# A change to a kernel

A Trainium2 kernel in Tile for eight cores. Each change is traced through the code before it is run; then its result is given, and at the end why.

## The inputs

From the reference program:

~~~python
kernel_name = 'mk_flamingo_gated_d1_seqx_r2_40905b'
~~~

The reference program's inputs, by name, type and shape, before any split over the cores:

~~~text
x: bfloat16 [4, 2048, 512]
ctx_1024: bfloat16 [4, 154, 512]
g_xattn: bfloat16 [1]
g_ffn: bfloat16 [1]
L0_xattn_Wq: bfloat16 [512, 512]
L0_xattn_Wk: bfloat16 [512, 512]
L0_xattn_Wv: bfloat16 [512, 512]
L0_xattn_Wo: bfloat16 [512, 512]
L0_ffn_W_r: bfloat16 [512, 512]
L0_ffn_W_k: bfloat16 [512, 512]
L0_ffn_W_v: bfloat16 [512, 512]
L0_ffn_mu_r: bfloat16 [512]
L0_ffn_mu_k: bfloat16 [512]
~~~

## The kernel

This version passes the check below.

~~~python
from contextlib import ExitStack
from functools import partial
import concourse.masks as masks
from concourse import mybir
from concourse.libnrt import ArmIdentity
from concourse.kernels.custom_comms.operand import get_peer_info
F = mybir.ActivationFunctionType
A = mybir.AluOpType
BF = mybir.dt.bfloat16
F32 = mybir.dt.float32
PE = mybir.EngineType.PE
ACT = mybir.EngineType.Activation
DVE = mybir.EngineType.DVE
POOL = mybir.EngineType.Pool
SP = mybir.EngineType.SP
T = 1024
D = 512
CTX = 154
REM = CTX - 128
H = 16
SCALE = 32 ** -0.5
GROUPS = [[5], [6, 7], [0, 1], [2, 3], [4]]
LIMIT = 75.0
ALL = [list(range(8))]
ORDER = """
    wu wu wu wu wu wu wu wu wu wu wu wu wu wu wu wu wu l4 wu wu wu wu wu l5 wu wu wu wu wu G4 wu G5 wu H4 wu H5 wu
    p4 wu wu wu wu wu p5 n4 gp0 n5 cu t4 gr0 cd ct l6 f4' gp1 l7 ml t5 G6 cc' f5' G7 H6 gr1 p6 tg kp0 H7 p7 n6 kp1
    kt0 n7 t6 kt1 t7 l3 U0 kb q4a f7' f6 gk0 l2 U1 kn0 q4ae' q6a Lk mu l1 mub G3 G2 q6b G1 H3 H2 q6ae' gk1 H1 l0
    kn1 s13 Lv p2 q6be' es0 s10 es1 x13 p3 vb G0 n2 va p1 vbe x10 t2' s12 H0 bad p0 s11 n3 x12 cnt n1 q4b Lr n0
    vae x11 s14 er q4be t0 x14 t1 fvs t3 s16 f3 s17 x16 A06 f0 f1 A05 R06 A04 x17 s19 R05 q2a R04 x19 s15 q2ae s18
    x15 q0a x18 q0b q0ae' A15 q0be' A14 R15 s00 s01 R14 x00 A17 B5' A07 q2b x01 R07 B4' R17 s03 q2be' s02 B7' A16
    x03 O5 R16 x02 B6' s07 X5 O4 x07 M5 s06 S5 X4 s05 O7 x06 V5 M4 P5 S4' x05 s04 N5 X7 O6 E5' x04 V4 M7 P4 S7'
    s09 X6 s08 x09 A00 V7 N4 P7 A01 M6 R00 A02 x08 E4 N7 A03 R01 F4 PF A10 R03 S6 E7 d0' R10 A13 F7 A11 R13 B0
    m00' R11 A12 C0 V6 B3 m10 B1' O0 P6 j00 C3 j10 N6 O3 R02 E6' R12 k5 X0 B2' X3 O1 a5 M0 hs S0 M3 b5' r5 d1 S3
    V0 X1 m01' v5 h5 m11 M1 V3 O2 j11 S1 u5 P3 k7 V1 j01 ent N3 r7 X2 a7 w5 E3 M2 b7' h7 r6 F3' S2 P1 d4 z5 v7 N1
    h6 m14 V2 j14 P2 E1 u7 k6 F1 m04' N2 w7 E2 a6 k4 z7 j04 F2' b6' r4 d3 halo a4 m13 b4 m03' v6 h4 j13 v4 u6 w6
    z6 k3 j03 hc u4 P0 r3 a3 N0 w4 z4 E0 b3' h3 k2 F0' d2 v3 a2 m12 m02' b2 r2 j12 u3 v2 h2 w3 z3 j02 k0 u2 w2 z2
    r0 a0 b0' k1 h0 v0 a1 b1' r1 u0 w0 z0 vx1 vy1 h1 ux1 uy1 wx1 wy1 zx1 zy1
"""
def input_shard_spec():
    return {
        "x": (("core_a", "core_b"), "hbm", None),
        "ctx_1024": (("core_a", "core_b"), None, None),
    }
def kernel(tc, ins, outs):
    nc = tc.nc
    out = outs[0][:, :, :].rearrange("b (h i p) d -> p (b h) i d", h=2, p=128)
    with (
        tc.sbuf_pool(name="const", bufs=1) as cp,
        tc.sbuf_pool(name="work", bufs=2) as wp,
        tc.psum_pool(name="psB", bufs=4) as pb,
    ):
        ctx_a = cp.tile([128, D], BF, name="ctx_a")
        ctx_b = cp.tile([REM, D], BF, name="ctx_b")
        x = cp.tile([128, 8, D], BF, name="x")
        xin = ins["x"][0, :, :].rearrange("(i p) d -> p i d", p=128)
        def wt_load(key, name):
            w = cp.tile([128, 4, D], BF, name=name)
            nc.sync.dma_start_transpose(out=w[:], in_=ins[key][:, :])
            return w
        mu_b = cp.tile([128, 2, 4], BF, name="mu_b")
        g_b = cp.tile([128, 2], BF, name="g_b")
        nc.sync.dma_start(out=x[:, 4, :], in_=xin[:, 4, :])
        nc.scalar.dma_start(out=x[:, 5, :], in_=xin[:, 5, :])
        wq_t = wt_load("L0_xattn_Wq", "wq_t")
        nc.scalar.dma_start(out=ctx_a[:], in_=ins["ctx_1024"][0, 0:128, :])
        nc.scalar.dma_start(out=ctx_b[:], in_=ins["ctx_1024"][0, 128:CTX, :])
        nc.sync.dma_start(out=x[:, 6, :], in_=xin[:, 6, :])
        nc.sync.dma_start(out=x[:, 7, :], in_=xin[:, 7, :])
        wk_t = wt_load("L0_xattn_Wk", "wk_t")
        nc.sync.dma_start(out=x[:, 0:4, :], in_=xin[:, 0:4, :])
        wv_t = wt_load("L0_xattn_Wv", "wv_t")
        with nc.allow_non_contiguous_dma(reason="small vectors"):
            nc.scalar.dma_start(out=g_b[:, 0:1], in_=ins["g_xattn"][:].unsqueeze(0).to_broadcast([128, 1]))
            nc.scalar.dma_start(out=g_b[:, 1:2], in_=ins["g_ffn"][:].unsqueeze(0).to_broadcast([128, 1]))
        wo_t = wt_load("L0_xattn_Wo", "wo_t")
        fk_t, fr_t, fv_t = (cp.tile([128, 4, D], BF, name=n) for n in ("fk_t", "fr_t", "fv_t"))
        def mu_load(alt):
            with nc.allow_non_contiguous_dma(reason="small vectors"):
                nc.scalar.dma_start(out=mu_b[:, 0, :], in_=ins["L0_ffn_mu_r"][:].rearrange("(a p) -> p a", p=128))
                nc.scalar.dma_start(out=mu_b[:, 1, :], in_=ins["L0_ffn_mu_k"][:].rearrange("(a p) -> p a", p=128))
        def ffn_load(w, key, alt):
            nc.sync.dma_start_transpose(out=w[:], in_=ins[key][:, :])
        ident = cp.tile([128, 128], BF, name="ident")
        masks.make_identity(nc, ident[:])
        ctx_t = cp.tile([128, 4, CTX], BF, name="ctx_t")
        kt = cp.tile([128, 4, CTX], BF, name="kt")
        kb = cp.tile([128, 4, 128], BF, name="kb")
        vm = cp.tile([128, H, 33], BF, name="vm")
        vr = cp.tile([128, 4, 4, 33], BF, name="vr")
        ones = cp.tile([128, 128], BF, name="ones")
        diag = cp.tile([128, 128], BF, name="diag")
        heads = cp.tile([128, 4], BF, name="heads")
        mhalf = cp.tile([128, 1], F32, name="mhalf")
        nc.vector.memset(mhalf[:], -0.5)
        escale = cp.tile([128, 3], F32, name="escale")
        unsafe = cp.tile([128, 1], F32, name="unsafe")
        unsafes = cp.tile([128, 8, 1], F32, name="unsafes")
        flag = cp.tile([128, 1], mybir.dt.int32, name="flag")
        mu1 = cp.tile([128, 2, 4, 256], BF, name="mu1")
        tg = cp.tile([128, 2], F32, name="tg")
        tgh = cp.tile([128, 1], F32, name="tgh")
        nc.gpsimd.memset(kb[:], 0.0)
        nc.gpsimd.memset(vm[:, :, 32:33], 1.0)
        nc.gpsimd.memset(vr[:], 0.0)
        nc.vector.memset(ones[:], 1.0)
        nc.vector.memset(diag[:], 0.0)
        nc.vector.memset(heads[:], 0.0)
        for i in range(4):
            nc.gpsimd.memset(vr[32 * i : 32 * i + REM, :, i, 32:33], 1.0)
            nc.vector.memset(diag[32 * i : 32 * i + 32, 32 * i : 32 * i + 32], 1.0)
            nc.vector.memset(heads[32 * i : 32 * i + 32, i : i + 1], 1.0)
        st = {}
        def copy(alt, engines):
            return (nc.scalar.copy, nc.vector.tensor_copy)[(engines == "va") ^ alt]
        def warm(alt):
            if "wu" not in st:
                st["wu"] = pa.tile([128, 2, 512], F32, name="wu", tag="A")
            nc.tensor.matmul(st["wu"][:, 0, 0:128], lhsT=ones[:], rhs=ones[:], start=True, stop=True)
        def ctx_main(alt):
            pt = st["ct"] = pb.tile([128, 4, 128], BF, name="tr", tag="B")
            for c in range(4):
                nc.tensor.transpose(pt[:, c, :], ctx_a[:, c * 128 : c * 128 + 128], ident[:])
        def ctx_main_copy(alt):
            copy(alt, "av")(ctx_t[:, :, 0:128], st["ct"][:])
        def ctx_rest(alt):
            pt = st["cu"] = pb.tile([128, 4, 32], BF, name="tr", tag="B")
            for c in range(4):
                nc.tensor.transpose(pt[:, c, 0:REM], ctx_b[:, c * 128 : c * 128 + 128], ident[0:REM, 0:REM])
        def ctx_rest_copy(alt):
            copy(alt, "av")(ctx_t[:, :, 128:CTX], st["cu"][:, :, 0:REM])
        def keys(a, alt):
            kp = st["kp", a] = pb.tile([128, 2, 256], F32, name="kp", tag="B")
            for g in range(2):
                for c in range(4):
                    k = (2 * a + g) * 128
                    nc.tensor.matmul(kp[:, g, 0:CTX], lhsT=wk_t[:, c, k : k + 128], rhs=ctx_t[:, c, :], start=(c == 0), stop=(c == 3))
        def keys_copy(a, alt):
            copy(alt, "av")(kt[:, 2 * a : 2 * a + 2, :], st["kp", a][:, :, 0:CTX])
        def keys_rest(alt):
            for i in range(4):
                s = slice(32 * i, 32 * i + 32)
                nc.gpsimd.tensor_copy(kb[s, :, 32 * i : 32 * i + REM], kt[s, :, 128:CTX])
        gram = cp.tile([128, 4, 128], BF, name="gram")
        gk = cp.tile([128, 4, CTX], BF, name="gk")
        top = cp.tile([128, 5], F32, name="top")
        bad = cp.tile([128, 1], BF, name="bad")
        BOUND = LIMIT * LIMIT / 16.0
        def gram_mm(a, alt):
            gp = st["gp", a] = pb.tile([128, 2, 128], F32, name="gp", tag="B")
            for g in range(2):
                for c in range(4):
                    w = wq_t[:, c, (2 * a + g) * 128 : (2 * a + g) * 128 + 128]
                    nc.tensor.matmul(gp[:, g, :], lhsT=w, rhs=w, start=(c == 0), stop=(c == 3))
        def gram_mask(a, alt):
            nc.vector.tensor_tensor(gram[:, 2 * a : 2 * a + 2, :], st["gp", a][:], diag[:].unsqueeze(1).to_broadcast([128, 2, 128]), op=A.mult)
        def gram_keys(a, alt):
            u = st["U", a] = pb.tile([128, 2, 256], F32, name="u", tag="B")
            for g in range(2):
                nc.tensor.matmul(u[:, g, 0:CTX], lhsT=gram[:, 2 * a + g, :], rhs=kt[:, 2 * a + g, :], start=True, stop=True)
        def keys_gram(a, alt):
            s = slice(2 * a, 2 * a + 2)
            nc.vector.tensor_tensor(gk[:, s, :], st["U", a][:, :, 0:CTX], kt[:, s, :], op=A.mult)
        def key_norms(a, alt):
            kn = st["kn", a] = pb.tile([128, 2, 2, 4], F32, name="kn", tag="B")
            for j, k in enumerate((0, CTX - 128)):
                for g in range(2):
                    nc.tensor.matmul(kn[:, j, g, :], lhsT=gk[:, 2 * a + g, k : k + 128], rhs=heads[:], start=True, stop=True)
        def key_scale(a, alt):
            kn = st["kn", a]
            nc.vector.reduce_max(top[:, a : a + 1], kn[:, 0, :, :].rearrange("p b c -> p (b c)"), axis=mybir.AxisListType.X)
            nc.vector.tensor_scalar(escale[:, a : a + 1], top[:, a : a + 1], BOUND, SCALE, op0=A.is_le, op1=A.mult)
            nc.vector.reduce_max(top[:, 2 + a : 3 + a], kn[:].rearrange("p a b c -> p (a b c)"), axis=mybir.AxisListType.X)
        def key_flag(alt):
            nc.vector.reduce_max(top[:, 4:5], top[:, 2:4], axis=mybir.AxisListType.X)
            nc.vector.tensor_scalar(bad[:], top[:, 4:5], BOUND, None, op0=A.is_gt)
        def key_count(alt):
            cnt = st["cnt"] = pb.tile([128, 1], F32, name="cnt", tag="B")
            nc.tensor.matmul(cnt[:], lhsT=ones[:], rhs=bad[:], start=True, stop=True)
        def rest_scale(alt):
            nc.vector.tensor_scalar(escale[:, 2:3], st["cnt"][:], 0.5, SCALE, op0=A.is_lt, op1=A.mult)
            nc.vector.tensor_copy(unsafe[:], st["cnt"][:])
        stat = cp.tile([128, 2, 8, 6], F32, name="stat")
        mv = cp.tile([128, 2, 8, 2], F32, name="mv")
        ve = cp.tile([128, 2, 8], F32, name="ve")
        rstd = cp.tile([128, 2, 8], F32, name="rstd")
        xT = cp.tile([128, 8, 4, 128], BF, name="xT")
        qT = cp.tile([128, 4, T], BF, name="qT")
        pm = cp.tile([128, H, T], BF, name="pm")
        pr = cp.tile([128, 4, T], BF, name="pr")
        x2 = x
        x1 = cp.tile([128, 4, D], BF, name="x1")
        nT = cp.tile([128, 4, T + 16], BF, name="nT")
        hs = cp.tile([128, 4], BF, name="hs")
        hr = cp.tile([128, 4], BF, name="hr")
        rx = [cp.tile([128, 7, D], BF, name=f"rx{i}") for i in range(8)]
        def av(i, h, alt):
            s = slice(i * 128, i * 128 + 128)
            ps = st["av", i, h] = pb.tile([128, 8, 33], F32, name="av", tag="B")
            for k in range(2):
                nc.tensor.matmul(ps[:, 4 * k : 4 * k + 4, :], lhsT=pr[:, 2 * h + k, s], rhs=vr[:, 2 * h + k, :, :], start=(k == 0), stop=False, skip_group_check=True)
            for k in range(8):
                nc.tensor.matmul(ps[:, k, :], lhsT=pm[:, 8 * h + k, s], rhs=vm[:, 8 * h + k, :], start=False, stop=(k == 7), skip_group_check=True)
        def norm(i, h, alt):
            ps = st["av", i, h]
            if ("ao", i) not in st:
                st["ao", i] = wp.tile([128, D], BF, name="ao", bufs=4)
            ao = st["ao", i]
            rc = wp.tile([128, 8, 1], F32, name="rc")
            nc.vector.reciprocal(rc[:], ps[:, :, 32:33])
            nc.vector.tensor_tensor(
                ao[:, h * 256 : h * 256 + 256].rearrange("p (h d) -> p h d", h=8), ps[:, :, 0:32], rc[:].to_broadcast([128, 8, 32]), op=A.mult)
        def ao_t(i, alt):
            ao = st.pop(("ao", i))
            if alt:
                st["aoT", i] = wp.tile([128, 4, 128], BF, name="aoT", bufs=3)
                nc.sync.dma_start_transpose(out=st["aoT", i][:], in_=ao[:])
                return
            pt = st["aop", i] = pb.tile([128, 4, 128], BF, name="tr", tag="B")
            for c in range(4):
                nc.tensor.transpose(pt[:, c, :], ao[:, c * 128 : c * 128 + 128], ident[:])
        def ao_copy(i, alt):
            t = st["aoT", i] = wp.tile([128, 4, 128], BF, name="aoT", bufs=3)
            copy(alt, "av")(t[:], st["aop", i][:])
        def o_proj(i, alt):
            ps = st["o", i] = pb.tile([128, 512], F32, name="o", tag="B")
            for c in range(4):
                nc.tensor.matmul(ps[:], lhsT=st["aoT", i][:, c, :], rhs=wo_t[:, c, :], start=(c == 0), stop=(c == 3))
        def residual(i, alt):
            nc.vector.scalar_tensor_tensor(x2[:, i, :], st["o", i][:], 1.0, x[:, i, :], op0=A.mult, op1=A.add, accum_out=stat[:, 1, i, 0:1])
        def mean(i, alt):
            nc.vector.tensor_scalar(mv[:, 1, i, 0:1], stat[:, 1, i, 0:1], -1.0 / D, None, op0=A.mult)
        def squares(i, alt):
            xn = st["xn", i] = wp.tile([128, D], BF, name="xn2", bufs=4)
            q = mv[:, 1, i, 1:2]
            if alt:
                nc.vector.scalar_tensor_tensor(xn[:], x2[:, i, :], mv[:, 1, i, 0:1], x2[:, i, :], op0=A.add, op1=A.mult, accum_out=q)
            else:
                nc.scalar.activation(xn[:], x2[:, i, :], F.Square, bias=mv[:, 1, i, 0:1], accum_out=q)
        def var(i, alt):
            nc.vector.tensor_scalar(ve[:, 1, i : i + 1], mv[:, 1, i, 1:2], 1.0 / D, 1e-5, op0=A.mult, op1=A.add)
        def power(i, alt):
            nc.gpsimd.tensor_tensor(rstd[:, 1, i : i + 1], ve[:, 1, i : i + 1], mhalf[:], op=A.pow)
        def apply(i, alt):
            nc.vector.tensor_scalar(st["xn", i][:], x2[:, i, :], mv[:, 1, i, 0:1], rstd[:, 1, i : i + 1], op0=A.add, op1=A.mult)
        def n_t(i, alt):
            if alt:
                nc.sync.dma_start_transpose(out=nT[:, :, 16 + i * 128 : 16 + i * 128 + 128], in_=st["xn", i][:])
                return
            pt = st["np", i] = pb.tile([128, 4, 128], BF, name="tr", tag="B")
            for c in range(4):
                nc.tensor.transpose(pt[:, c, :], st["xn", i][:, c * 128 : c * 128 + 128], ident[:])
        def n_copy(i, alt):
            copy(alt, "av")(nT[:, :, 16 + i * 128 : 16 + i * 128 + 128], st["np", i][:])
        def span(k):
            n, a = len(GROUPS[k]) * 128, 15 + GROUPS[k][0] * 128
            return n, nT[:, :, a + 1 : a + 1 + n], nT[:, :, a : a + n]
        def diff(k, alt):
            n, cur, prev = span(k)
            d = st["d", k] = wp.tile([128, 4, 256], BF, name="d")
            (nc.gpsimd if alt else nc.vector).tensor_tensor(d[:, :, 0:n], cur, prev, op=A.subtract)
        def mix_mul(k, w, alt):
            n, cur, prev = span(k)
            m = st["xm", k, w] = wp.tile([128, 4, 256], BF, name="xm%d" % w)
            (nc.gpsimd if alt else nc.vector).tensor_tensor(m[:, :, 0:n], st["d", k][:, :, 0:n], mu1[:, w, :, 0:n], op=A.mult)
        def mix_add(k, w, alt):
            n, cur, prev = span(k)
            m = st["xm", k, w]
            nc.vector.tensor_tensor(m[:, :, 0:n], m[:, :, 0:n], cur, op=A.add)
            for j, i in enumerate(GROUPS[k]):
                st["mix", i, w] = m[:, :, j * 128 : j * 128 + 128]
        def ffn_psum(shape, name):
            pool, tag = (pf, "F") if pf else (pb, "B")
            return pool.tile(shape, F32, name=name, tag=tag)
        def k_proj(i, alt):
            ps = st["k", i] = ffn_psum([128, 4, 128], "k")
            for g in range(4):
                for c in range(4):
                    nc.tensor.matmul(ps[:, g, :], lhsT=fk_t[:, c, g * 128 : g * 128 + 128], rhs=st["mix", i, 1][:, c, :], start=(c == 0), stop=(c == 3))
        def relu(i, alt):
            rl = st["rl", i] = wp.tile([128, 4, 128], BF, name="rl")
            nc.scalar.activation(rl[:], st["k", i][:], F.Relu)
        def square(i, alt):
            ka, rl = wp.tile([128, 4, 128], BF, name="ka"), st["rl", i]
            st["ka", i] = ka
            if alt:
                nc.vector.tensor_tensor(ka[:], rl[:], rl[:], op=A.mult)
            else:
                nc.scalar.activation(ka[:], rl[:], F.Square)
        def r_proj(i, alt):
            ps = st["r", i] = ffn_psum([128, 512], "r")
            for c in range(4):
                nc.tensor.matmul(ps[:], lhsT=st["mix", i, 0][:, c, :], rhs=fr_t[:, c, :], start=(c == 0), stop=(c == 3))
        def tanh(i, alt):
            th = st["th", i] = wp.tile([128, 512], BF, name="th")
            nc.scalar.activation(th[:], st["r", i][:], F.Tanh, scale=0.5)
        PIECES = (slice(0, D), slice(0, D // 2), slice(D // 2, D))
        def v_proj(i, alt, h=0):
            n = PIECES[h]
            if h < 2:
                st["v", i] = ffn_psum([128, 512], "v")
            for c in range(4):
                nc.tensor.matmul(st["v", i][:, n], lhsT=st["ka", i][:, c, :], rhs=fv_t[:, c, n], start=(c == 0), stop=(c == 3))
        def gate(i, alt, h=0):
            n = PIECES[h]
            if h < 2:
                st["u", i] = wp.tile([128, 512], BF, name="u")
            nc.vector.scalar_tensor_tensor(st["u", i][:, n], st["th", i][:, n], 1.0, st["v", i][:, n], op0=A.add, op1=A.mult)
        def result(i, alt, h=0):
            n = PIECES[h]
            (nc.gpsimd if alt else nc.vector).tensor_tensor(x2[:, i, n], st["u", i][:, n], x2[:, i, n], op=A.add)
        def send(i, alt=0, h=0):
            n = PIECES[h]
            for arm in tc.SwitchCoreId([POOL], n=128):
                r = arm.logical % 8
                if r:
                    to = get_peer_info(arm.pa, ArmIdentity(phys(arm, 0), n=128).pa)
                    cc.remote_dma(rx[i][:, r - 1, n], x2[:, i, n], remote_sem=sems[8 if h == 2 else i], pid=to.peer_pid, routing_id=to.peer_routing_id, dma_engine_mask=to.peer_dma_mask)
        def stores(order):
            for arm in tc.SwitchCoreId([POOL, SP], n=128):
                if arm.logical % 8 == 0:
                    for i, h in order:
                        n = PIECES[h]
                        nc.sync.dma_start(out=out[:, 0, i, n], in_=x2[:, i, n])
                        cc.wait_inc(sems[8 if h == 2 else i], SEM_TOTAL, acquire=[rx[i][:, :, n]])
                        nc.sync.dma_start(out=out[:, 1:8, i, n], in_=rx[i][:, :, n])
        def last_token(alt):
            nc.vector.tensor_copy(hs[:], nT[:, :, T + 15])
            nc.vector.tensor_scalar(hr[:], hs[:], 0.0, None, op0=A.mult)
        def first_token(alt):
            nc.vector.tensor_copy(nT[:, :, 15], hr[:])
        def phys(arm, r):
            want = arm.logical - arm.logical % 8 + r
            return next(k for k in range(128) if ArmIdentity(k, n=128).logical == want)
        def mask_bits(r):
            a = next(ArmIdentity(k, n=128) for k in range(128) if ArmIdentity(k, n=128).logical == r)
            z = ArmIdentity(phys(a, 0), n=128)
            return bin(get_peer_info(a.pa, z.pa).peer_dma_mask).count("1")
        SEM_TOTAL = sum(mask_bits(r) for r in range(1, 8))
        def ln1_stats(i, alt):
            nc.vector.bn_stats(stat[:, 0, i, :], x[:, i, :])
        def ln1_moments(i, alt):
            nc.vector.bn_aggr(mv[:, 0, i, :], stat[:, 0, i, :])
        def ln1_var(i, alt):
            nc.vector.tensor_scalar(ve[:, 0, i : i + 1], mv[:, 0, i, 1:2], 1e-5, None, op0=A.add)
        def ln1_power(i, alt):
            nc.gpsimd.tensor_tensor(rstd[:, 0, i : i + 1], ve[:, 0, i : i + 1], mhalf[:], op=A.pow)
        def ln1_apply(i, alt):
            nc.vector.tensor_scalar(x1[:, i % 4, :], x[:, i, :], mv[:, 0, i, 0:1], rstd[:, 0, i : i + 1], op0=A.subtract, op1=A.mult)
        def x_t(i, alt):
            if alt:
                nc.sync.dma_start_transpose(out=xT[:, i, :, :], in_=x1[:, i % 4, :])
                return
            pt = st["xp", i] = pb.tile([128, 4, 128], BF, name="tr", tag="B")
            for c in range(4):
                nc.tensor.transpose(pt[:, c, :], x1[:, i % 4, c * 128 : c * 128 + 128], ident[:])
        def x_copy(i, alt):
            copy(alt, "va")(xT[:, i, :, :], st["xp", i][:])
        def q_proj(i, h, alt):
            ps = st["q", i, h] = pb.tile([128, 2, 256], F32, name="q", tag="B")
            for g in range(2):
                for c in range(4):
                    k = (2 * h + g) * 128
                    nc.tensor.matmul(ps[:, g, :], lhsT=wq_t[:, c, k : k + 128], rhs=xT[:, i : i + 2, c, :], start=(c == 0), stop=(c == 3))
        def q_copy(i, h, alt, engines):
            copy(alt, engines)(qT[:, 2 * h : 2 * h + 2, i * 128 : i * 128 + 256], st["q", i, h][:])
        def v_main(alt):
            ps = st["vp"] = pb.tile([128, D], F32, name="vp", tag="B")
            for c in range(4):
                nc.tensor.matmul(ps[:], lhsT=ctx_t[:, c, 0:128], rhs=wv_t[:, c, :], start=(c == 0), stop=(c == 3))
        def v_main_copy(alt):
            nc.vector.tensor_scalar(vm[:, :, 0:32], st["vp"][:].rearrange("p (h d) -> p h d", h=H), tg[:, 0:1], None, op0=A.mult)
        def v_rest(alt):
            ps = st["vq"] = pb.tile([128, 4, 32], F32, name="vq", tag="B")
            for c in range(4):
                for i in range(4):
                    w = wv_t[:, c, :].rearrange("p (g i d) -> p g i d", g=4, i=4)[:, :, i, :]
                    nc.tensor.matmul(ps[32 * i : 32 * i + REM, :, :], lhsT=ctx_t[:, c, 128:CTX], rhs=w, start=(c == 0), stop=(c == 3))
        def v_rest_copy(alt):
            for i in range(4):
                s = slice(32 * i, 32 * i + REM)
                nc.vector.tensor_scalar(vr[s, :, i, 0:32], st["vq"][s, :, :], tg[s, 0:1], None, op0=A.mult)
        def gates(alt):
            nc.scalar.activation(tg[:], g_b[:], F.Tanh)
        def scale_v(alt):
            nc.vector.tensor_scalar(tgh[:], tg[:, 1:2], 0.5, None, op0=A.mult)
            nc.vector.tensor_scalar(fv_t[:].rearrange("p a d -> p (a d)"), fv_t[:].rearrange("p a d -> p (a d)"), tgh[:, 0:1], None, op0=A.mult)
        def mu_minus(alt):
            nc.vector.tensor_scalar(mu1[:, :, :, 0], mu_b[:], 1.0, None, op0=A.subtract)
        def mu_spread(alt):
            nc.gpsimd.tensor_copy(mu1[:, :, :, 1:256], mu1[:, :, :, 0:1].to_broadcast([128, 2, 4, 255]))
        def score(hf, n, alt):
            s = slice(hf * 512, hf * 512 + 512)
            ps = st["s", hf, n] = pa.tile([128, 2, 512], F32, name="s", tag="A")
            g, j = 2 * (n // 5), n % 5
            for k in range(2):
                if j == 4:
                    nc.tensor.matmul(ps[:, k, :], lhsT=kb[:, g + k, :], rhs=qT[:, g + k, s], start=True, stop=True)
                else:
                    r = slice(32 * (2 * (j % 2) + k), 32 * (2 * (j % 2) + k) + 32)
                    nc.tensor.matmul(ps[:, k, :], lhsT=kt[r, g + j // 2, 0:128], rhs=qT[r, g + j // 2, s], start=True, stop=True)
        def exp(hf, n, alt):
            s = slice(hf * 512, hf * 512 + 512)
            g, j = 2 * (n // 5), n % 5
            p, e = (pr[:, g : g + 2, s], 2) if j == 4 else (pm[:, 4 * g + 2 * j : 4 * g + 2 * j + 2, s], n // 5)
            nc.scalar.activation(p, st["s", hf, n][:], F.Exp, scale=escale[:, e : e + 1])
        steps = {
            "wu": warm, "ct": ctx_main, "cc": ctx_main_copy, "cu": ctx_rest, "cd": ctx_rest_copy, "kb": keys_rest,
            "bad": key_flag, "cnt": key_count, "er": rest_scale, "tg": gates, "ml": mu_load, "Lk": partial(ffn_load, fk_t, "L0_ffn_W_k"), "Lr": partial(ffn_load, fr_t, "L0_ffn_W_r"), "Lv": partial(ffn_load, fv_t, "L0_ffn_W_v"),
            "va": v_main, "vae": v_main_copy, "vb": v_rest, "vbe": v_rest_copy, "mu": mu_minus, "mub": mu_spread, "fvs": scale_v,
            "hs": last_token, "hc": first_token,
        }
        for a in range(2):
            for n, f in dict(kp=keys, kt=keys_copy, gp=gram_mm, gr=gram_mask, U=gram_keys, gk=keys_gram, kn=key_norms, es=key_scale).items():
                steps[n + str(a)] = partial(f, a)
        for i in (0, 2, 4, 6):
            for h in range(2):
                n = f"q{i}" + "ab"[h]
                steps.update({n: partial(q_proj, i, h), n + "e": partial(q_copy, i, h, engines="va")})
        for hf in range(2):
            for j in range(10):
                steps.update({f"s{hf}{j}": partial(score, hf, j), f"x{hf}{j}": partial(exp, hf, j)})
        TILE = dict(l=ln1_stats, G=ln1_moments, H=ln1_var, p=ln1_power, n=ln1_apply, t=x_t, f=x_copy, B=ao_t, C=ao_copy, O=o_proj, X=residual, M=mean, S=squares, V=var, P=power, N=apply, E=n_t, F=n_copy,
                    k=k_proj, a=relu, b=square, r=r_proj, h=tanh, v=v_proj, u=gate, w=result, z=send)
        for i in range(8):
            steps.update({n + str(i): partial(f, i) for n, f in TILE.items()})
            for n, f in dict(v=v_proj, u=gate, w=result, z=send).items():
                steps.update({f"{n}{p}{i}": partial(f, i, h=h) for h, p in enumerate("xy", 1)})
            for h in range(2):
                steps.update({f"A{h}{i}": partial(av, i, h), f"R{h}{i}": partial(norm, i, h)})
        for k in range(len(GROUPS)):
            steps[f"d{k}"] = partial(diff, k)
            for w in range(2):
                steps.update({f"m{w}{k}": partial(mix_mul, k, w), f"j{w}{k}": partial(mix_add, k, w)})
        def do(words):
            for word in words.split():
                steps[word.rstrip("'")](alt=word.endswith("'"))
        def safe_scores(i):
            s = slice(i * 128, i * 128 + 128)
            p = rx[0][:, 0:4, :].rearrange("p a (b k) -> p (a b) k", k=128)
            q = rx[0][:, 4, :].rearrange("p (h k) -> p h k", k=32)
            top, rest = (wp.tile([128, H], F32, name=n) for n in ("rowmax", "rest"))
            rs = pb.tile([128, H, 32], F32, name="rs", tag="B")
            for g in range(4):
                nc.tensor.matmul(rs[:, 4 * g : 4 * g + 4, :].rearrange("p i k -> p (i k)"), lhsT=qT[:, g, s], rhs=kb[:, g, :], start=True, stop=True)
            nc.vector.reduce_max(rest[:], rs[:, :, 0:REM], axis=mybir.AxisListType.X)
            nc.vector.memset(q, 0.0)
            for g in range(4):
                hs_ = slice(4 * g, 4 * g + 4)
                ms = [pf.tile([128, 128], F32, name="ms", tag="F") for k in range(4)]
                for k in range(4):
                    r = slice(32 * k, 32 * k + 32)
                    nc.tensor.matmul(ms[k][:], lhsT=qT[r, g, s], rhs=kt[r, g, 0:128], start=True, stop=True)
                for k in range(4):
                    nc.vector.reduce_max(top[:, 4 * g + k : 4 * g + k + 1], ms[k][:], axis=mybir.AxisListType.X)
                nc.vector.tensor_tensor(top[:, hs_], top[:, hs_], rest[:, hs_], op=A.max)
                nc.vector.tensor_scalar(top[:, hs_], top[:, hs_], -SCALE, None, op0=A.mult)
                for k in range(4):
                    h = 4 * g + k
                    nc.scalar.activation(p[:, h, :], ms[k][:], F.Exp, scale=SCALE, bias=top[:, h : h + 1])
                    nc.scalar.activation(q[:, h, 0:REM], rs[:, h, 0:REM], F.Exp, scale=SCALE, bias=top[:, h : h + 1])
                pt = pb.tile([128, 4, 128], BF, name="tr", tag="B")
                for k in range(4):
                    nc.tensor.transpose(pt[:, k, :], p[:, 4 * g + k, :], ident[:])
                nc.vector.tensor_copy(pm[:, hs_, s], pt[:])
            pt = pb.tile([128, 4, 128], BF, name="tr", tag="B")
            for g in range(4):
                nc.tensor.transpose(pt[:, g, :], q[:, 4 * g : 4 * g + 4, :].rearrange("p i k -> p (i k)"), ident[:])
            nc.vector.tensor_copy(pr[:, :, s], pt[:])
        def halo():
            for arm in tc.SwitchCoreId([POOL], n=128):
                r = arm.logical % 8
                if r % 2 == 0:
                    to = get_peer_info(arm.pa, ArmIdentity(phys(arm, r + 1), n=128).pa)
                    cc.remote_dma(hr[:], hs[:], remote_sem=hsem, pid=to.peer_pid, routing_id=to.peer_routing_id, dma_engine_mask=to.peer_dma_mask & -to.peer_dma_mask)
                else:
                    cc.wait_inc(hsem, 1, acquire=[hr[:]])
        if True:
            front, scores = ExitStack(), ExitStack()
            pa, pf = scores.enter_context(tc.psum_pool(name="psA", bufs=2)), None
            with tc.manual_schedule(engines={PE, POOL, ACT, DVE, SP}):
                words = ORDER.split()
                for word in words:
                    print('TOK', nc.get_next_instruction_name(), word)
                    if word == "PF":
                        scores.close()
                        pf = front.enter_context(tc.psum_pool(name="psF", bufs=4))
                    elif word == "ent":
                        cc = front.enter_context(tc.collective(replica_groups=ALL, shared_outs=[hr[:], unsafes[:], *[t[:] for t in rx]], sems=11))
                        hsem, usem, *sems = cc.sems
                        cc.remote_dma_broadcast_einops(unsafes[:], unsafe[:], remote_sem=usem, repeat="R p f -> S p R f")
                    elif word == "halo":
                        halo()
                        cc.wait_inc(usem, 16, acquire=[unsafes[:]])
                    else:
                        do(word)
                stores([(int(word[-1]), "xy".find(word[1]) + 1) for word in words if word[0] == "z"])
                nc.vector.reduce_max(flag[:], unsafes[:].rearrange("p r f -> p (r f)"), axis=mybir.AxisListType.X)
                again = nc.values_load(flag[0:1, 0:1], min_val=0, max_val=128)
            front.close()
            pf = front.enter_context(tc.psum_pool(name="psF", bufs=4))
            with tc.If(again > 0):
                nc.sync.dma_start(out=x[:], in_=xin)
                for i in range(8):
                    do(" ".join(w + str(i) for w in "l G H p n t f".split()))
                for i in (0, 2, 4, 6):
                    do(f"q{i}a q{i}ae q{i}b q{i}be")
                for i in range(8):
                    safe_scores(i)
                    do(" ".join(w + str(i) for w in "A0 A1 R0 R1 B C O X M S V P N E F".split()))
                do("hs")
                with tc.collective(replica_groups=ALL, shared_outs=[hr[:], *[t[:] for t in rx]], sems=9) as cc:
                    hsem, *sems = cc.sems
                    halo()
                    do("hc")
                    for k, tiles in enumerate(GROUPS):
                        do(" ".join(w + str(k) for w in "d m1 j1 m0 j0".split()))
                        for i in tiles:
                            do(" ".join(w + str(i) for w in "k a b r h v u w z".split()))
                    stores([(i, 0) for tiles in GROUPS for i in tiles])
            front.close()
~~~

## The check

Each version is built for the chip and then run in the instruction-level simulator with its race detector on. The run must end, and the outputs must be finite and agree with the reference within bounds. A version can fail by a data race, a semaphore race, a deadlock, NaN or inf, wrong values, a read of memory that it has not written, or a refusal by the build. The simulator fills memory that was never written with NaN and refuses most reads of bytes that still belong to an earlier tile. Tile gives a tile its slot at its first write; tiles of one tag take their slots in the order in which the code first writes them, while other ready work may be reordered; a deadlock over slots is found when the kernel is built.

## Change 1, to the kernel above

~~~diff
--- before.py
+++ after.py
@@ -24,18 +24,18 @@
 ALL = [list(range(8))]
 ORDER = """
     wu wu wu wu wu wu wu wu wu wu wu wu wu wu wu wu wu l4 wu wu wu wu wu l5 wu wu wu wu wu G4 wu G5 wu H4 wu H5 wu
-    p4 wu wu wu wu wu p5 n4 gp0 n5 cu t4 gr0 cd ct l6 f4' gp1 l7 ml t5 G6 cc' f5' G7 H6 gr1 p6 tg kp0 H7 p7 n6 kp1
-    kt0 n7 t6 kt1 t7 l3 U0 kb q4a f7' f6 gk0 l2 U1 kn0 q4ae' q6a Lk mu l1 mub G3 G2 q6b G1 H3 H2 q6ae' gk1 H1 l0
-    kn1 s13 Lv p2 q6be' es0 s10 es1 x13 p3 vb G0 n2 va p1 vbe x10 t2' s12 H0 bad p0 s11 n3 x12 cnt n1 q4b Lr n0
-    vae x11 s14 er q4be t0 x14 t1 fvs t3 s16 f3 s17 x16 A06 f0 f1 A05 R06 A04 x17 s19 R05 q2a R04 x19 s15 q2ae s18
-    x15 q0a x18 q0b q0ae' A15 q0be' A14 R15 s00 s01 R14 x00 A17 B5' A07 q2b x01 R07 B4' R17 s03 q2be' s02 B7' A16
-    x03 O5 R16 x02 B6' s07 X5 O4 x07 M5 s06 S5 X4 s05 O7 x06 V5 M4 P5 S4' x05 s04 N5 X7 O6 E5' x04 V4 M7 P4 S7'
-    s09 X6 s08 x09 A00 V7 N4 P7 A01 M6 R00 A02 x08 E4 N7 A03 R01 F4 PF A10 R03 S6 E7 d0' R10 A13 F7 A11 R13 B0
-    m00' R11 A12 C0 V6 B3 m10 B1' O0 P6 j00 C3 j10 N6 O3 R02 E6' R12 k5 X0 B2' X3 O1 a5 M0 hs S0 M3 b5' r5 d1 S3
-    V0 X1 m01' v5 h5 m11 M1 V3 O2 j11 S1 u5 P3 k7 V1 j01 ent N3 r7 X2 a7 w5 E3 M2 b7' h7 r6 F3' S2 P1 d4 z5 v7 N1
-    h6 m14 V2 j14 P2 E1 u7 k6 F1 m04' N2 w7 E2 a6 k4 z7 j04 F2' b6' r4 d3 halo a4 m13 b4 m03' v6 h4 j13 v4 u6 w6
-    z6 k3 j03 hc u4 P0 r3 a3 N0 w4 z4 E0 b3' h3 k2 F0' d2 v3 a2 m12 m02' b2 r2 j12 u3 v2 h2 w3 z3 j02 k0 u2 w2 z2
-    r0 a0 b0' k1 h0 v0 a1 b1' r1 u0 w0 z0 vx1 vy1 h1 ux1 uy1 wx1 wy1 zx1 zy1
+    p4 wu wu wu wu wu p5 n4 gp0 n5 cu t4 gr0 cd ct l6 f4' t5 gp1 cc f5 G6 ml l7 q4b gr1 tg G7 H6 H7 kp0 p6 q4be'
+    p7 n6 kp1 kt0 n7 t6 l2 kt1 U0 t7 kb q4a f6 f7' G2 gk0 H2 mu l3 q6a p2 q4ae' Lr mub l1 kn0 q6b G3 q6ae' n2 es0
+    l0 s13 t2' q6be s10 x13 U1 va G0 H3 G1 H0 gk1 p3 Lv x10 H1 p0 n3 s12 vae p1 kn1 t3 x12 es1 s11 f3 vb Lk bad
+    x11 s17 n0 cnt vbe q2b x17 er s14 n1 t0' q2be s19 x14 fvs q2a t1' x19 s16 q2ae A04 x16 s15 R04 A07 x15 s18 R07
+    A05 A06 x18 R05 q0a R06 A14 q0ae' A16 R14 A15 s01 R16 B4' s00 x01 A17 R15 q0b R17 B6' x00 s03 q0be s04 B5' x03
+    O4 x04 B7' s08 X4 O6 x08 M4 s07 S4 X6 s06 O5 x07 V4 M6 P4 S6' x06 s02 N4 X5 O7 E4' x02 V6 M5 P6 S5' s09 X7 s05
+    x09 A03 V5 N6 P5 A00 M7 R03 E6 x05 A02 N5 A01 R00 F6 PF R02 A13 S7 E5 R13 A10 F5 V7 R01 P7 R10 B3 d0' A11 C3
+    N7 A12 R11 B0 E7' O3 m00' C0 m10 R12 O0 B1' j10 X3 k5 j00 B2' M3 X0 r5 S3' a5 M0 b5 V3 d1 O1 P3 h5 hs m01' m11
+    S0 O2 X1 N3 v5 M1 V0 j11 S1 P0 j01 E3 ent k7 N0 V1 u5 E0 F3' a7 r7 w5 F0 d4 b7 X2 r6 P1 h7 m14 halo M2 N1 v7
+    S2' h6 z5 j14 E1 V2 m04 k6 P2 F1 u7 N2 k4 w7 z7 a6 j04 hc b6' r4 d2 a4 b4 m12 m02' v6 h4 j12 v4 u6 w6 z6 k0
+    j02 u4 E2 a0 r0 F2' w4 z4 b0' k1 d3 h0 m13 m03' v0 a1 j13 b1 r1 u0 w0 z0 k3 h1 j03 v1 a3 b3' r3 u1 w1 z1 v3 h3
+    k2 u3 w3 z3 r2 a2 b2' h2 vx2 vy2 ux2 uy2 wx2 wy2 zx2 zy2
 """
 def input_shard_spec():
     return {
@@ -206,10 +206,8 @@
             if ("ao", i) not in st:
                 st["ao", i] = wp.tile([128, D], BF, name="ao", bufs=4)
             ao = st["ao", i]
-            rc = wp.tile([128, 8, 1], F32, name="rc")
-            nc.vector.reciprocal(rc[:], ps[:, :, 32:33])
             nc.vector.tensor_tensor(
-                ao[:, h * 256 : h * 256 + 256].rearrange("p (h d) -> p h d", h=8), ps[:, :, 0:32], rc[:].to_broadcast([128, 8, 32]), op=A.mult)
+                ao[:, h * 256 : h * 256 + 256].rearrange("p (h d) -> p h d", h=8), ps[:, :, 0:32], ps[:, :, 32:33].to_broadcast([128, 8, 32]), op=A.divide)
         def ao_t(i, alt):
             ao = st.pop(("ao", i))
             if alt:
~~~

### Trace

1. The diff, hunk by hunk.
   - Hunk 1 replaces the `ORDER` string. It touches the order of first writes for PSUM tags "A", "B" and "F", for the `wp` tags (`ao`, `aoT`, `xn2`, `d`, `xm0`, `xm1`, `rl`, `ka`, `th`, `u`), and the words `ent`, `halo`, `PF` and `z…`. The split tile becomes 2 (`vx2 vy2 … zx2 zy2`).
   - Hunk 2, in `norm`, drops the SBUF tile `rc` and its reciprocal. The `tensor_tensor` becomes `ps[:, :, 0:32]` divided by `ps[:, :, 32:33].to_broadcast([128, 8, 32])`, written to `ao`.

2. Do all words exist in `steps`? The loop over `range(8)` builds `f"{n}{p}{i}"`, so `vx2` through `zy2` exist. In `stores`, `"zx2"` gives (2, 1), `"zy2"` gives (2, 2) and `"z5"` gives (5, 0). Half 2 uses `sems[8]`; `sems=11` less `hsem` and `usem` leaves indices 0..8. The names close.

3. Can tag "B" (4 slots) deadlock? The first allocations are gp0, cu, t4, ct, t5, gp1, q4b, kp0, kp1, t6, U0, t7, q4a. It is enough that for each allocation n the readers of n−4 are placed earlier.
   - t5 takes gp0's slot, and `gr0` is earlier. gp1 takes cu's (`cd` earlier), q4b takes t4's (`f4'` earlier), kp0 takes ct's (`cc` earlier).
   - Middle: cnt takes va's slot after `vae`; q2b takes kn1's after `es1`; A04 takes vb's after `vbe`; A06 takes q2a's after `q2ae`; q0b takes A14's after `R14`.
   - Late: E6 takes O5's after `X5`, A13 takes A00's after `R00`, E5 takes E6's after `F6`, B3 takes A01's after `R01`, O3 takes B3's after `C3`, E2 takes O2's after `X2`.
   No cycle is found.

4. Tags "A" and "F". Scores run in pairs: s13, s10, then x13, x10, s12; later s09, s05, x09, x05, and only then `PF`. Both score tiles are therefore read before `scores.close()`. In "F" the order is k5, r5, v5, k7, r7, r6, v7, k6, k4, r4, v6, v4, k0, and so on. r7 takes k5's slot after `a5`, r6 takes r5's after `h5`, v7 takes v5's after `u5`, k0 takes k4's after `a4`, and vx2 takes r3's after `h3`. This closes.

5. Work tags. `ao` fills as 4, 7, 5, 6; R03 then reuses tile 4's slot, whose last read is `B4'`, placed earlier. `aoT` (3 slots) runs 4, 6, 5, 7, 3, 0, 1, 2; `B7'` follows `O4`, `B1'` follows `O7`, and `B2'` follows `O3`. `xm1` runs over groups 0, 1, 4, 2, 3: `m14` follows `k5`, `m12` follows `k6` and `k7`, `m13` follows `k4`. `ka` at `b6'` follows `v5`, and `b2` follows `v1`. `th` at `h2` follows `u1`. These close.

6. A04 follows x10..x14, `vae` and `vbe`; A14 follows x15..x19. `d0'` reads tile 5 and the last column of tile 4, after `E4'` and `F5`; `d4` follows `F3'`; `d2` follows `hc`; `d3` follows `F2'`. Nothing is read ahead of its writer.

7. Collectives. `er` writes `unsafe` before `ent`. `hs` comes after `E7'` and before `halo`; `hc` comes after `halo`. Every `z` comes after `ent`. The Pool wait for `hsem` on odd cores is met by the even core's send, which sits at the same word. Neither a hang nor a changed semaphore count is found here.

8. Operand check on the new division. The tile is `ps = st["av", i, h] = pb.tile([128, 8, 33], F32, …)`, and `pb` is `tc.psum_pool(name="psB", bufs=4)`. Input 0 is `ps[:, :, 0:32]`, in PSUM. Input 1 is `ps[:, :, 32:33].to_broadcast([128, 8, 32])`, in PSUM too. Shapes agree at [128, 8, 32], the output `ao` is bf16 in SBUF, and the footprint is 8·33·4 = 1056 bytes in one bank, so shape and space are sound.

9. Is input 1 perhaps a pointer scalar, which would not count? A pointer scalar is a [P, 1] operand with one value per partition. Here there are eight denominators per partition, spread along the free dimension with a zero step, passed to `tensor_tensor` as its second stream. It is a tensor input.

10. The Trainium skill, under "PSUM — Partial Sum Buffer", says a VectorE instruction may take at most one tensor input from PSUM, and that a second one is read as zeros with no error raised. Being the same tile or bank does not lift this. The earlier text met the rule: `reciprocal` had one PSUM input, and the multiply took `ps` from PSUM with `rc` from SBUF. Removing `rc` removes the only SBUF copy of the denominators.

11. Do other `tensor_tensor` calls already do so? `keys_gram` takes `st["U", a]` from PSUM and `kt` from SBUF; `gram_mask` takes `gp` from PSUM and `diag` from SBUF; `gate` takes `th` from SBUF and `v` from PSUM; `residual` takes `o` from PSUM and `x` from SBUF. None has two PSUM tensors, so the new form is unique, and `norm` runs sixteen times in the main path and again in the `If` block.

12. What would follow if it were built? With the second input read as zero, `ao` would be x/0, hence inf or NaN through `o_proj` into `x2`. Whether the simulator copies that chip behaviour is not in the printed lines. An operand combination with a stated limit of one is, however, visible from the memory spaces alone when the instruction is made, before anything runs.

13. Weighing: the new order closes in every slot chain and every writer-reader pair traced. The one fault is the two-PSUM-input divide in `norm`, and it is present on every schedule. The forecast is that the build refuses this instruction; inf after a division by zero is second, and a pass remains possible only if neither build nor simulator enforces the limit.

Verdict before the run: the build refuses it (chance of passing: 14 in 100).

### Result

The version was refused by the build.

~~~text
AssertionError: tensor_tensor: in0 and in1 cannot both be in PSUM; an instruction reads at most one non-scalar input from PSUM (copy one to SBUF first)
~~~

## Trying a fix

Steps 8 to 10 found this fault: the message's in0 is `ps[:, :, 0:32]` and its in1 the broadcast `ps[:, :, 32:33]`, both in PSUM. The denominators need an SBUF copy in `norm`, which serves all its calls; the divide and the new `ORDER` can stay.

~~~diff
--- before.py
+++ after.py
@@ -207,6 +207,8 @@
                 st["ao", i] = wp.tile([128, D], BF, name="ao", bufs=4)
             ao = st["ao", i]
+            rc = wp.tile([128, 8, 1], F32, name="rc")
+            nc.vector.tensor_copy(rc[:], ps[:, :, 32:33])
             nc.vector.tensor_tensor(
-                ao[:, h * 256 : h * 256 + 256].rearrange("p (h d) -> p h d", h=8), ps[:, :, 0:32], ps[:, :, 32:33].to_broadcast([128, 8, 32]), op=A.divide)
+                ao[:, h * 256 : h * 256 + 256].rearrange("p (h d) -> p h d", h=8), ps[:, :, 0:32], rc[:].to_broadcast([128, 8, 32]), op=A.divide)
         def ao_t(i, alt):
             ao = st.pop(("ao", i))
~~~

The copy reads one PSUM input, and the divide then reads `ps` from PSUM and `rc` from SBUF, so the assertion holds. `rc` has the shape and slots it had in the passing kernel, so space is unchanged. The remaining risks are `A.divide`, which the passing kernel uses nowhere, and a fault of the new order that the refusal hid; the slot chains recounted at the end of `ORDER` close, so a pass is likelier. Chance of passing: 77 in 100.

The patched version stopped with an error in the simulator.

~~~text
concourse.bass_interp.WorkerFailure: Worker process crashed during simulation: 1 (exit code 1), 2 (exit code 1), 3 (exit code 1), 4 (exit code 1), 5 (exit code 1), 6 (exit code 1), 7 (exit code 1), 8 (exit code 1)
Worker 1 raised NotImplementedError: DVE TensorTensor wait:S[DVE_88]>=73 out=[dt.bfloat16@ao_692_set:[[512, 128], [1, 256]]] in=[dt.float32@av_674_set:[[264, 128], [33, 8], [1, 32]], dt.float32@rc_693_set:[[8, 128], [1, 8], [0, 32]]] op=AluOpType.divide  update:S[DVE_88]++1 layer=timed_kernel: divide has no VectorE implementation on trn2 (neuron-cc rejects it); use GpSimd
(The other workers' errors are in this exception's `raised`, and on stderr.)
~~~

### A second try, on top of the first

The first fault is gone: in0 in the message is the PSUM tile `av` and in1 the SBUF tile `rc`. Its patch fell short by keeping the change's second fault, which the refusal had hidden. All eight workers crashed; worker 1's message says `divide` has no VectorE implementation on trn2. `op=A.divide`, set by the change in `norm`, brings this about at the first `norm` executed. The message points to GpSimd, but that engine cannot access PSUM, where in0 lies, so moving the call would need a copy of the numerators as well. The quotient must instead come from operations VectorE has: `reciprocal` of the denominators into `rc`, with PSUM as its one input, then a multiply. No other printed call uses `A.divide`. Both lines of that hunk were the fault; the new `ORDER` stays.

~~~diff
--- before.py
+++ after.py
@@ -208,7 +208,7 @@
             ao = st["ao", i]
             rc = wp.tile([128, 8, 1], F32, name="rc")
-            nc.vector.tensor_copy(rc[:], ps[:, :, 32:33])
+            nc.vector.reciprocal(rc[:], ps[:, :, 32:33])
             nc.vector.tensor_tensor(
-                ao[:, h * 256 : h * 256 + 256].rearrange("p (h d) -> p h d", h=8), ps[:, :, 0:32], rc[:].to_broadcast([128, 8, 32]), op=A.divide)
+                ao[:, h * 256 : h * 256 + 256].rearrange("p (h d) -> p h d", h=8), ps[:, :, 0:32], rc[:].to_broadcast([128, 8, 32]), op=A.mult)
         def ao_t(i, alt):
             ao = st.pop(("ao", i))
~~~

`norm` is now the form that passed in the original kernel: one PSUM input for the reciprocal, one PSUM and one SBUF input for the multiply. The build of the new `ORDER` got through to simulation, so no slot deadlock stopped it. What remains untested is everything after the first `norm`: the later reads, the sends and stores around `zx2` and `zy2`, and the race detector. The traced writers precede their readers, which makes a pass very likely. Chance of passing: 93 in 100.

The patched version passed the check.

The run confirms the restored `reciprocal` and multiply together with the new `ORDER`, though not on a chip. The patch cures both faults and gives up the divide. "Both lines of that hunk were the fault" is false: the hunk removed two lines and altered a third. "The quotient must instead come" overstates it. `norm` was the one place to mend.

## Why change 1 failed

Two rules decide this case. A VectorE instruction reads at most one tensor input from PSUM; the Trainium skill's page on PSUM gives this limit, and the build enforces it. It depends only on which operands are tensors and where they live, so no order of words in `ORDER` avoids it. VectorE also has no elementwise divide on trn2, as the simulator showed once the first fault was gone. The original lines kept both rules: `rc` held the result of `reciprocal` in SBUF, and the second operation was a multiply.

On a chip. The build refuses this version, so no program exists and nothing reaches a chip.

The trace in hindsight. The forecast of a refusal was right. Steps 8 to 10 decided it. Step 13 is false at "The one fault": `op=A.divide` on VectorE was a second one, hidden by the refusal and shown by the first try. No step asked whether the engine has the operation, and step 12 reasons about its result as if it had. Step 7 is false at "The Pool wait for `hsem`": without `block_collective=True`, `cc.wait_inc` executes no wait and holds no engine, and this core's later reads and writes of `hr` wait for the count. The even core's send still supplies that count, so the conclusion holds. Step 10 is false at "the only SBUF copy of the denominators": `rc` held their reciprocals; the PSUM limit it cites stands. Step 11 lists `gate` and `residual` among the `tensor_tensor` calls, but both are `scalar_tensor_tensor`; its count of PSUM inputs is right. The result settles the doubt in step 13 about enforcement of the PSUM limit. The patched version's pass agrees with the finding of steps 3 to 6 that the new order closes.

To carry over. When a change folds an SBUF intermediate into a VectorE instruction with two tensor inputs, check the pool of both tensor inputs: two slices of one PSUM tile are still two PSUM inputs, and a broadcast of several values per partition is not a scalar operand. Check also that the engine has the new operation: an operand fault can hide a missing one.
